# A change to a kernel

A Trainium2 kernel in raw Bass. Each change is traced through the code before it is run; then its result is given, and at the end why.

## The inputs

From the reference program:

~~~python
kernel_name = 'mk_gnn_resnorm_d1_gnn_r8_5393a1'
~~~

The reference program's inputs, by name, type and shape:

~~~text
x: float32 [6250, 128]
src: int32 [206250]
dst: int32 [206250]
edge_attr_32: float32 [206250, 32]
edge_attr_32_n2: float32 [206250, 32]
edge_weight: float32 [206250]
L0_gnn_rad_W1: float32 [32, 128]
L0_gnn_rad_b1: float32 [128]
L0_gnn_rad_W2: float32 [128, 128]
L0_gnn_rad_b2: float32 [128]
L0_gnn_sph_W1: float32 [32, 128]
L0_gnn_sph_b1: float32 [128]
L0_gnn_sph_W2: float32 [128, 128]
L0_gnn_sph_b2: float32 [128]
L0_gnn_Wq: float32 [128, 128]
L0_gnn_Wk: float32 [128, 128]
L0_gnn_Wv: float32 [128, 128]
~~~

## The kernel

This version passes the check below. Parts that the changes do not touch are left out, as marked.

~~~python
import concourse.bass as bass
from concourse import mybir
from contextlib import ExitStack
D = 128
H = 8
HD = 16
R = 32
G = 512
TG = G // 128
W = 32
NPART = 3
QW = 128 // NPART
BS, BA, LOADED = 4, 4, 32
RS, RA = 40, 44
USE_S, USE_A = 3, 4
def rows_upto(g, rate):
    return rate * g // 4
def registers(rate, block, others=0):
    most = max(rows_upto(b + block, rate) - rows_upto(b, rate) for b in range(0, 4, block))
    return -(-(others + most) // 4) * 4
QL = 2
LS, LA = registers(RS, BS, QL), registers(RA, BA)
def row_tiles(n_groups, rate, lag, taken):
    at, u, done = [], 0, 0
    while True:
        while rows_upto(done, rate) < 128 * (u + 1):
            done += 1
        fit = [g for g in (*range(done + lag, n_groups - 1), *range(done + lag - 1, done, -1))
               if g < n_groups - 1 and g not in taken]
        if not fit:
            return at
        at.append(fit[0])
        u += 1
def row_plan(n_groups):
    at_s = row_tiles(n_groups, RS, USE_S, ())
    at_a = row_tiles(n_groups, RA, USE_A, at_s)
    return at_s, at_a
NORM_LAG, NORM_GAP = 3, 8
GUESS, NEWTON = float(0x5F3759DF), 11
def norm_plan(n_nodes, n_edges, n_groups):
    at, g = [], 0
    for c in range(n_nodes // 128):
        g = max(-(-(c + 1) * 128 * n_edges // (n_nodes * G)) + NORM_LAG, g + NORM_GAP)
        if g > n_groups - 12 and g != n_groups - 4:
            break
        at.append(g)
    return at
def groups(n_edges):
    ng = -(-n_edges // G)
    return ng + (-ng) % 4
def gnn_program(nc, n_edges, xT, xN, srcT, dstT, dstB, dst0, dstQ, cutT, rowS, rowA, ef, w1, b1, w2r, w2s, b2r, b2s, wq, wk, wv, cst, lim, out):
# ... lines 52 to 55 left out
    ALU = mybir.AluOpType
    ACT = mybir.ActivationFunctionType
    AX = mybir.AxisListType
    N = xT.shape[1]
    NG = dst0.shape[0]
    T = NG * TG
    NC = -(-N // 128)
    NW = -(-N // W)
    NQ = -(-(NW * W + QW + 1) // 128) * 128
    NF = N // 128
    TAIL = N - NF * 128
    CUT = TAIL // 16 * 16
    NE = -(-n_edges // G)
    SE = TG * min(16, NG // 2)
    NP = -(-NE // 2)
    NQP = -(-NE // 4)
    assert NQ < 32768 and N >= 128
    KS, ES, DS, QS, HS, MS, OS, WS = 15, 3, 2, 4, 4, 4, 3, 6
    HX = min(7, NE - 1, SE // TG, -(-NC // 4) - 2)
# ... lines 75 to 78 left out
    KT = TG - 1
    at_n = norm_plan(N, n_edges, NE)
    use_n = {g: c for c, g in enumerate(at_n)}
    NN = len(at_n)
    LC = max(0, NE - 6)
    late = [c for c, g in enumerate(at_n) if g > NE - 12]
    left = list(range(NN, NC))
    NL = len(left)
    batches = [left[i:i + 4] for i in range(0, NL, 4)]
    assert len(batches) <= 8 and len(late) <= 1
    def gathered(g):
        return KT if g in use_s or g in use_a else TG
    kvtab = nc.dram_tensor("kvtab", [NC * 128, 2 * D], f32, kind="Internal").ap()
    qtab = nc.dram_tensor("qtab", [NQ, NPART * D], bf16, kind="Internal").ap()
    dst16 = nc.dram_tensor("dst16", [NG, G], i16, kind="Internal").ap()
    u8 = mybir.dt.uint8
    KVROW, QROW, QBYTES = 4 * 2 * D, 2 * NPART * D, 128 * 2 * D
# ... lines 96 to 99 left out
    with ctx:
        def sb(name, shape, dt):
            return ctx.enter_context(nc.sbuf_tensor(name, shape, dt))
        def sem(name):
            return nc.alloc_semaphore(name)
        sp, pool, act, dve, pe = nc.sync, nc.gpsimd, nc.scalar, nc.vector, nc.tensor
        hidden = ctx.enter_context(nc.psum_tensor("hidden", [128, 4, 512], f32))
        HB = [hidden[:, i, :] for i in range(4)]
        bank = HB + [ctx.enter_context(nc.psum_tensor(f"bank{i}", [128, 512], f32)) for i in range(4, 8)]
        WB = bank[4:6]
        QB = bank[6]
        SB = bank[7]
        accT = sb("accT", [128, NQ], f32)
        srcS = sb("srcS", [128, T], i32)
        cutS = sb("cutS", [128, T], f32)
        rel = sb("rel", [128, T], f32)
        basep = sb("basep", [128, NG], f32)
        basei = sb("basei", [1, NG], i32)
        baseq = sb("baseq", [1, 2], i32)
        npass = sb("npass", [1, 1], i32)
        cS = sb("cS", [128, 1 + W + 3 + 256 + W], f32)
        pidx = cS[:, 0:1]
        iota = cS[:, 1:1 + W]
        pmask = cS[0:3, 1 + W:4 + W]
        centre = cS[:, 4 + W:4 + W + 128]
        fold = cS[:, 4 + W + 256:4 + W + 256 + W]
        eye = cS[:, 4 + W + 128:4 + W + 256]
        W1 = sb("W1", [128, D], f32)
        W2r = sb("W2r", [D, D], f32)
        W2s = sb("W2s", [D, D], f32)
        B1 = sb("B1", [D, 2], f32)
        b2p = sb("b2p", [3, 512], bf16)
        b2f = sb("b2f", [128, D], f32)
        coef = sb("coef", [128, 2, 2 * TG * H], f32)
        ones3 = sb("ones3", [3, 128], bf16)
# ... lines 135 to 140 left out
        step = sb("step", [128, 1], f32)
        sq = sb("sq", [128, max(1, NL), D], f32)
        kvh = sb("kvh", [128, HX * TG, 2 * D], f32)
        assert BS == 4 and (NE - 1) % 4 >= 2
        rowsS = sb("rowsS", [NG // 4, LS], i32)
        rowsA = sb("rowsA", [NG // 4, 4 // BA * LA], i32)
# ... lines 147 to 154 left out
        warm = sb("warm", [128, 1], f32)
        first = sem("m_first")
        m_kv = [sem(f"m_kv{i}") for i in range(KS)]
        m_ef = [sem(f"m_ef{i}") for i in range(ES)]
        m_db = [sem(f"m_db{i}") for i in range(DS)]
        m_qw = [sem(f"m_qw{i}") for i in range(QS)]
        m_l1, m_si, m_w, m_q, m_ot, m_oh = [
            sem(f"m_{n}") for n in ("l1", "si", "w", "q", "ot", "oh")]
        m_t1, m_t2, m_rd, m_al, m_msg, m_sc, m_acc, m_up = [
            sem(f"m_{n}") for n in ("t1", "t2", "rd", "al", "msg", "sc", "acc", "up")]
        m_part, m_fold, m_bias = sem("m_part"), sem("m_fold"), sem("m_bias")
        m_cut = sem("m_cut")
        m_half, m_qc = sem("m_half"), sem("m_qc")
        m_sq, m_nw, m_y = sem("m_sq"), sem("m_nw"), sem("m_y")
        m_sd, m_rr = sem("m_sd"), sem("m_rr")
        f_t, f_sq, f_sd, f_rs, f_y = [sem(f"f_{n}") for n in ("t", "sq", "sd", "rs", "y")]
        m_out = [sem(f"m_out{i}") for i in range(2)]
        m_kvS = [sem(f"m_kvS{i}") for i in range(2)]
        m_kvA = [sem(f"m_kvA{i}") for i in range(2)]
        last = sem("m_last")
        sems = range(first.num, last.num + 1)
        f_out = sem("f_out")
        with ExitStack() as pre:
            def psb(name, shape, dt):
                return pre.enter_context(nc.sbuf_tensor(name, shape, dt))
            assert T <= ES * 2 * G and T <= DS * 4 * G
            dsti = eft[:, :, :, :].rearrange("p k a g -> p (k a g)")[:, 0:T].bitcast(i32)
            db16 = dbt[:, :, :, :].rearrange("p b a g -> p (b a g)")[:, 0:T]
            dbi = cutS[:, :].bitcast(i32)
            d0i = psb("d0i", [128, NG], i32)
            WA = psb("WA", [D, 3 * D], f32)
            KN, QN = 2 * KS, 5
            qx = psb("qx", [128, QN, 4, NPART, D], bf16)
            def kvs(b, n):
                return kvt[:, b % KN // 2, 2 * (b % 2):2 * (b % 2) + n, :]
            def qs(b):
                return qx[:, b % QN, :, :, :]
# ... lines 192 to 215 left out
            NK = -(-NC // 2)
            NQB = -(-NC // 4)
            XC = 1024
            cuts = [0, 256] + list(range(XC, N, XC))
            s_xt = [sem(f"s_xt{i}") for i in range(len(cuts))]
            def flat(t):
                return t.rearrange("n g -> (n g)").rearrange("(p c) -> p c", p=128)
            sp.dma_start(WA[:, 0:D], wk).then_inc(s_wkv, 16)
            sp.dma_start(WA[:, D:2 * D], wv).then_inc(s_wkv, 16)
            for i, c in enumerate(cuts):
                e = cuts[i + 1] if i + 1 < len(cuts) else N
                sp.dma_start(accT[:, c:e], xT[:, c:e]).then_inc(s_xt[i], 16)
            sp.dma_start(WA[:, 2 * D:3 * D], wq).then_inc(s_wq, 16)
            act.dma_start(srcS[:, 0:SE], srcT[:, 0:SE]).then_inc(s_src, 16)
# ... lines 230 to 236 left out
            act.dma_start(dsti[:, :], dstT).then_inc(s_dst, 16)
            pool.memset(accT[:, N:NQ], 0.0).then_inc(s_set, 1)
            pool.memset(ones[:, :], 1.0).then_inc(s_set, 1)
            pool.memset(ones3[:, :], 1.0).then_inc(s_set, 1)
# ... lines 241 to 249 left out
            def pair(c):
                lo = c // 2 * 2
                return lo * 128, min(2, NC - lo)
            def nodes(c):
                lo, k = pair(c)
                return accT[:, lo:lo + k * 128].rearrange("p (m a) -> p a m", a=k)[:, c % 2, :]
            def xload(c):
                lo, k = pair(c)
                return max(i for i, a in enumerate(cuts) if a <= min(lo + k * 128 - 1, N - 1))
# ... lines 259 to 261 left out
            for c in range(NC):
# ... lines 263 to 272 left out
                if c == NC * 11 // 16:
                    pe.wait_ge(s_bad, 1)
                    pe.matmul(SB[:, 0:1], ones[:, :], mm[:, 4:5], start=True, stop=True).then_inc(s_badp, 1)
            act.wait_ge(s_eps, 1)
            act.activation(warm[:, :], eps[:, :], ACT.Silu)
            for b in range(NK):
# ... lines 279 to 282 left out
                act.activation(kvs(b, n), HB[b % 3][:, 0:n * 256].rearrange("p (a f) -> p a f", a=n),
                               ACT.Copy).then_inc(s_kvc, 1)
            dch = [0]
            def link(ins):
                dch[0] += 1
                ins.then_inc(s_d, 1)
                dve.wait_ge(s_d, dch[0])
            def grouped(t):
                return t.rearrange("p (g t) -> p g t", t=TG)
            def spread(t):
                return t[:, :].rearrange("p (g a) -> p g a", a=1).broadcast_to([128, NG, TG])
            def pairs(t):
                return t[:, 0:NG].rearrange("p (u k) -> p u k", k=2)
            def first_of_pair(t):
                return pairs(t)[:, :, 0:1].broadcast_to([128, NG // 2, 2])
# ... lines 298 to 315 left out
            link(dve.tensor_scalar(mm[0:1, 8:9], mm[0:1, 7:8], 0.0, None, ALU.is_lt))
            dve.tensor_tensor(mm[0:1, 4:5], mm[0:1, 4:5], mm[0:1, 8:9], ALU.add).then_inc(s_bad, 1)
            dve.tensor_tensor(b2f[:, :], b2w[:, 0:D], b2w[:, D:2 * D], ALU.add).then_inc(s_w1, 1)
            bs, br_, bt = b2w[0:3, 2 * D:3 * D], b2w[0:3, 3 * D:4 * D], b2t[:, :]
            link(dve.tensor_tensor(bs, b2w[0:3, 0:D], b2w[0:3, D:2 * D], ALU.add))
# ... lines 321 to 337 left out
            dve.tensor_tensor(grouped(rel[:, :]), grouped(dsti[:, :]), spread(base), ALU.subtract).then_inc(s_win, 1)
            dve.tensor_scalar(pairs(basep), first_of_pair(base), pidx, None, ALU.add).then_inc(s_win, 1)
            dve.tensor_copy(basei[:, :], base[0:1, :]).then_inc(s_win, 1)
            dve.tensor_scalar(baseq[:, :], base[0:1, 0:2], float(QROW), None, ALU.mult).then_inc(s_win, 1)
            nkv, nqo = [0] * KN, [0] * QN
# ... lines 343 to 352 left out
            def features(q, signal):
                sp.dma_start(eft[:, q % ES, :, :], ef[2 * q:2 * q + 2, :, :].rearrange("a p g -> p a g")
                             ).then_inc(signal, 16)
            def destinations(b, signal):
                sp.dma_start(dbt[:, b % DS, :, :].rearrange("p a g -> p (a g)"),
                             dst16[4 * b:4 * b + 4, :].rearrange("(o a) g -> o (a g)", o=1)
                             .broadcast_to([128, 4 * G])).then_inc(signal, 16)
            def features_landed(q):
                return 16 * sum(i % ES == q % ES for i in range(1, q + 1))
            def destinations_landed(b):
                return 16 * sum(i % DS == b % DS for i in range(1, b + 1))
            XB = [HB[3], QB]
            PB = [(HB[0], HB[1]), (HB[2], SB)]
            def turn(h):
                pe.wait_ge(s_xg[h], 16 * TG)
                if h >= 2:
                    pe.wait_ge(s_xc, h - 1)
                for t in range(TG):
                    m = pe.matmul(XB[h % 2][:, t * 128:(t + 1) * 128], kvh[:, h * TG + t, 0:D], eye,
                                  start=True, stop=True)
                m.then_inc(s_xp, 1)
            def project(h):
                pe.wait_ge(s_xc, h + 1)
                if h >= 2:
                    pe.wait_ge(s_ha, h - 1)
                    pe.wait_ge(s_hd, h - 1)
                for t in range(TG):
                    m = pe.matmul(PB[h % 2][t // 2][:, (t % 2) * 256:(t % 2 + 1) * 256],
                                  xgT[:, h % 2, t * 128:(t + 1) * 128], WA[:, 0:2 * D], start=True, stop=True)
                    if t % 2 == 1:
                        m.then_inc(s_hp, 1)
# ... lines 384 to 398 left out
            def qpart(b, i):
                return qs(b)[:, 0:min(4, NC - 4 * b), i, :]
            def qleft(t, b):
                return t[:, b % 2, 0:min(4, NC - 4 * b), :]
            def qfull(b):
                n = min(4, NC - 4 * b)
                return WB[b % 2][:, 0:n * D].rearrange("p (a f) -> p a f", a=n)
            for b in range(NQB + 1):
                if b - 1 in at_x:
                    h = at_x.index(b - 1)
                    act.wait_ge(s_xp, h + 1)
                    if h >= 2:
                        act.wait_ge(s_hp, 2 * (h - 1))
                    act.activation(xgT[:, h % 2, :], XB[h % 2][:, :], ACT.Copy).then_inc(s_xc, 1)
                if b < NQB:
                    act.wait_ge(s_qp, b + 1)
                    if b >= QN:
                        act.wait_ge(s_qo[b % QN], 16 * (b // QN))
                    act.activation(qpart(b, 0), qfull(b), ACT.Copy).then_inc(s_q1, 1)
                if b >= 1:
                    act.wait_ge(s_r0, b)
                    act.activation(qpart(b - 1, 1), qleft(t1, b - 1), ACT.Copy).then_inc(s_q2, 1)
                if b == NQB // 2:
                    for i in range(KN):
                        act.wait_ge(s_kvo[i], nkv[i])
                if b - 3 in at_x:
                    h = at_x.index(b - 3)
                    act.wait_ge(s_hp, 2 * h + 1)
                    act.activation(kvh[:, h * TG:h * TG + 2, :], PB[h % 2][0][:, :].rearrange("p (a f) -> p a f", a=2),
                                   ACT.Copy).then_inc(s_ha, 1)
            for b in range(NQB + 1):
                if b < NQB:
# ... lines 431 to 488 left out
            for eng in (act, dve):
                eng.wait_ge(s_zo, 16 * len(range(NC * 128, NQ, 128)))
                for i in range(QN):
                    eng.wait_ge(s_qo[i], nqo[i])
# ... lines 493 to 501 left out
            pe.wait_ge(s_ha, HX)
            pe.wait_ge(s_hd, HX)
            pe.wait_ge(s_xc, HX)
            sp.wait_ge(s_win, 4)
            pe.wait_ge(s_w1, 5)
            act.wait_ge(s_w1, 5)
            pe.wait_ge(s_par, n_par)
            dve.wait_ge(s_set, 3)
        oh = sb("oh", [128, WS, TG, W], f32)
        part = sb("part", [128, 2, D], f32)
        partn = sb("partn", [128, 2, 2 * D], f32)
        hs = sb("hs", [128, HS, 2, G], f32)
        t2 = sb("t2", [128, TG, D], f32)
        msg = sb("msg", [128, MS, TG, D], f32)
        dve_base = [dve.alloc_register(f"dve_base{i}") for i in range(4)]
        sp_block = [sp.alloc_register(f"sp_block{i}") for i in range(LS)]
        sp_base, sp_row = sp_block[0:QL], sp_block[QL:LS]
        act_row = [act.alloc_register(f"act_row{i}") for i in range(LA)]
        with nc.Fori(0, passes):
            def start_of(reg, last):
                return bass.RuntimeValue.of_register_unchecked(reg, min_val=0, max_val=last)
            def kv_row(reg):
                return kv_bytes[bass.ds(start_of(reg, (N - 1) * KVROW), KVROW)].rearrange("(o f) -> o f", o=1)
            def sp_load(g):
                for a in range(0, LS, LOADED):
                    e = min(LS, a + LOADED)
                    sp.load(sp_block[a:e], rowsS[g // 4:g // 4 + 1, a:e])
            def sp_rows(g):
                for r in range(rows_upto(g, RS), rows_upto(g + 1, RS)):
                    u, p = r // 128, r % 128
                    if u < len(at_s):
                        if p == 0 and u >= 2:
                            sp.wait_ge(m_msg, at_s[u - 2] + 1)
                        sp.dma_start(kvS[p:p + 1, u % 2, :].bitcast(u8), kv_row(sp_row[r - rows_upto(g // BS * BS, RS)])
                                     ).then_inc(m_kvS[u % 2], 16)
            def query_rows(u, reg):
                if u >= QS:
                    sp.wait_ge(m_q, 2 * (u - QS) + 2)
                at = start_of(reg, NQ * QROW - QBYTES)
                sp.dma_start(qwt[:, u % QS, :].bitcast(u8),
                             q_bytes[bass.ds(at, QBYTES)].rearrange("(n f) -> n f", n=128)
                             ).then_inc(m_qw[u % QS], 16)
            def store(c):
                sp.wait_ge(m_y, c + 1)
                sp.dma_start(out[c * 128:(c + 1) * 128, :], partn[:, c % 2, D:2 * D]).then_inc(m_out[c % 2], 16)
            def rows(b):
                return sq[:, 4 * b:4 * b + len(batches[b]), :]
            def columns(b):
                return slice(batches[b][0], batches[b][-1] + 1)
            for i in range(QN):
                sp.wait_ge(s_qo[i], nqo[i])
            sp.wait_ge(s_zo, 16 * len(range(NC * 128, NQ, 128)))
            sp.load(sp_base, baseq[0:1, 0:QL])
            query_rows(0, sp_base[0])
            features(1, m_ef[1])
            for g in range(NE):
                if g % BS == 0:
                    sp_load(g)
                if g % 2 == 0 and g + 2 < NE:
                    query_rows(g // 2 + 1, sp_base[g // 2 % 2])
                b, q = g // 4 + 1, g // 4 + 2
                if b < NQP and (g == 0 or g % 4 == 2 and b >= 2):
                    if b >= DS:
                        sp.wait_ge(m_ot, 4 * (b - DS + 1))
                    destinations(b, m_db[b % DS])
                if g % 4 == 3 and q < NQP:
                    if q >= ES:
                        sp.wait_ge(m_l1, 8 * (q - ES + 1))
# ... lines 570 to 594 left out
            for i in range(2):
                sp.wait_ge(m_out[i], 16 * len(range(i, NN, 2)))
            for g in range(HX, NE):
                if g == SE // TG:
# ... lines 599 to 606 left out
            def l1(p):
                q = p // 2
                if q == 0:
                    pe.wait_ge(s_ef0, 16)
                else:
                    pe.wait_ge(m_ef[q % ES], features_landed(q))
                for i in range(2 * min(2, NE - 2 * p)):
                    if p >= 1:
                        pe.wait_ge(m_si, 2 * (p - 1) + i % 2 + 1)
                    pe.matmul(HB[i][:, :], W1[32 * i:32 * i + 32, :], eft[32 * i:32 * i + 32, q % ES, p % 2, :],
                              start=True, stop=True).then_inc(m_l1, 1)
            def gq(g):
                if g == 0:
                    pe.wait_ge(s_q3, NQB)
                    pe.wait_ge(s_tab, 48)
                if g >= 1:
                    pe.wait_ge(m_t2, g)
                pe.wait_ge(m_qw[g // 2 % QS], 16 * (g // 2 // QS + 1))
                pe.wait_ge(m_ot, g + 1)
                for t in range(TG):
                    m = pe.matmul(QB[:, t * D:(t + 1) * D], ot[:, g % OS, t * 128:(t + 1) * 128],
                                  qwt[:, g // 2 % QS, :], start=True, stop=True)
                m.then_inc(m_q, 1)
            def l2(g):
                pe.wait_ge(m_si, 2 * (g // 2) + 2)
                if g >= 2:
                    pe.wait_ge(m_bias, g - 1)
                for j, w2 in ((0, W2r), (1, W2s)):
                    for t in range(TG):
                        m = pe.matmul(WB[g % 2][:, t * D:(t + 1) * D], hs[:, g % HS, j, t * 128:(t + 1) * 128],
                                      w2[:, :], start=(g < 2 and j == 0 and t == 0), stop=(g >= 2 and j == 1),
                                      skip_group_check=True)
                if g < 2:
                    m = pe.matmul(WB[g % 2][:, :], ones3[:, :], b2p[:, :], start=False, stop=True,
                                  skip_group_check=True)
                m.then_inc(m_w, 1)
            def strips(g):
                return HB[NE - 1 - g] if g >= NE - 3 else SB
            def scat(g):
                pe.wait_ge(m_msg, g + 1)
                if g >= NE - 3:
                    pe.wait_ge(m_si, 2 * NP)
                elif g >= 1:
                    pe.wait_ge(m_acc, g)
                for t in range(TG):
                    m = pe.matmul(strips(g)[32 * t:32 * t + W, 0:D], oh[:, g % WS, t, :], msg[:, g % MS, t, :],
                                  start=True, stop=True)
                if g in use_n:
                    c = use_n[g]
                    m = pe.matmul(strips(g)[:, D:2 * D], accT[:, c * 128:(c + 1) * 128], centre,
                                  start=True, stop=True)
                m.then_inc(m_sc, 1)
            def scat_whole(g):
                pe.wait_ge(m_oh, g + 2)
                pe.wait_ge(m_half, 1)
                for t in range(TG):
                    if t == TG // 2:
                        pe.wait_ge(m_msg, g + 1)
                    m = pe.matmul(strips(g)[:, 2 * D:2 * D + W], msg[:, g % MS, t, :], oh[:, g % WS, t, :],
                                  start=(t == 0), stop=(t == TG - 1))
                m.then_inc(m_sc, 1)
            def parts(g):
                if g in use_n:
                    return partn[:, use_n[g] % 2, 0:D]
                return part[:, g % 2, :]
            def fold_tiles(g):
                pe.wait_ge(m_part, g + 1)
                pe.matmul(strips(g)[:, 2 * D:2 * D + W], parts(g), fold,
                          start=True, stop=True).then_inc(m_fold, 1)
            l1(0)
            for g in range(NE):
                if 3 <= g < NE - 2:
                    scat(g - 3)
                l2(g)
                if g == NE - 2:
                    scat(g - 3)
                    gq(g)
                if g == NE - 1:
                    gq(g)
                    scat(g - 3)
                if g >= 3:
                    fold_tiles(g - 3)
                if g < NE - 2:
                    gq(g)
                if g % 2 == 0 and g // 2 + 1 < NP:
                    l1(g // 2 + 1)
            scat(NE - 3)
            scat(NE - 2)
            fold_tiles(NE - 3)
            fold_tiles(NE - 2)
            scat_whole(NE - 1)
            pe.wait_ge(m_acc, NE)
            for b, cs in enumerate(batches):
                for j, c in enumerate(cs):
                    m = pe.matmul(bank[b][:, j * D:(j + 1) * D], accT[:, c * 128:(c + 1) * 128], centre,
                                  start=True, stop=True)
                m.then_inc(f_t, 1)
            def tiles(t):
                return t.rearrange("p (t f) -> p t f", t=TG)
            qlast = t1[:, NE % 2, :, :]
            def silu(p):
                n = min(2, NE - 2 * p)
                if p == 0:
                    act.wait_ge(s_tab, 48)
                if 2 * p + n > HS:
                    act.wait_ge(m_w, 2 * p + n - HS)
                act.wait_ge(m_l1, 4 * p + 2 * n)
                for j in range(2):
                    act.activation(hs[:, 2 * p % HS:2 * p % HS + n, j, :],
                                   hidden[:, 0:2 * n, :].rearrange("p (a j) f -> p a j f", j=2)[:, :, j, :],
                                   ACT.Silu, bias=B1[:, j:j + 1]).then_inc(m_si, 1)
            def bias(g):
                act.wait_ge(m_t1, g - 1)
                act.activation(tiles(WB[g % 2][:, :]),
                               b2f[:, :].rearrange("p (a f) -> p a f", a=1).broadcast_to([128, TG, D]),
                               ACT.Copy).then_inc(m_bias, 1)
            def act_rows_upto(g):
                return rows_upto(g, RA)
            def act_rows(g):
                for at, a, e in ((0, 0, min(LA, LOADED)), (2, LOADED, LA)):
                    if g % BA == at and a < e:
                        act.load(act_row[a:e], rowsA[g // BA:g // BA + 1, a:e])
                for r in range(act_rows_upto(g), act_rows_upto(g + 1)):
                    u, p = r // 128, r % 128
                    if u < len(at_a):
                        if p == 0 and u >= 2:
                            act.wait_ge(m_msg, at_a[u - 2] + 1)
                        act.dma_start(kvA[p:p + 1, u % 2, :].bitcast(u8), kv_row(act_row[r - rows_upto(g // BA * BA, RA)])
                                      ).then_inc(m_kvA[u % 2], 16)
            def square(c):
                g = at_n[c]
                act.wait_ge(m_part, g + 1)
                if c >= 1:
                    act.wait_ge(m_sq, c)
                act.activation(sq[:, 0, :], partn[:, c % 2, D:2 * D], ACT.Square, scale=D ** -0.5,
                               accum_out=ss[:, c:c + 1]).then_inc(m_sq, 1)
            def scale(c):
                act.wait_ge(m_nw, NEWTON * (c + 1))
                scale_by(c)
            def scale_by(c):
                act.activation(partn[:, c % 2, D:2 * D], partn[:, c % 2, D:2 * D], ACT.Copy,
                               scale=rs[:, c:c + 1]).then_inc(m_y, 1)
            def late_collect(g):
                act.wait_ge(m_sc, g + 1)
                if g >= 2:
                    act.wait_ge(m_fold, g - 1)
                if g in use_n:
                    c = use_n[g]
                    if c >= 2:
                        act.wait_ge(m_out[c % 2], 16 * (c // 2))
                    act.activation(partn[:, c % 2, :], strips(g)[:, 0:2 * D], ACT.Copy).then_inc(m_part, 1)
                else:
                    act.activation(part[:, g % 2, :], strips(g)[:, 0:D], ACT.Copy).then_inc(m_part, 1)
            for g in range(NE + 12):
                if g < NE and g % 2 == 0:
                    silu(g // 2)
                if 2 <= g < NE:
                    bias(g)
                if g - 5 in use_n and use_n[g - 5] not in late:
                    square(use_n[g - 5])
                if g - 12 in use_n and use_n[g - 12] not in late:
                    scale(use_n[g - 12])
                if g < NE:
                    act_rows(g)
                if g == min(3, NE - 1):
                    act.dma_start(cutS[:, SE:T], cutT[:, SE:T]).then_inc(m_cut, 16)
                if LC <= g - 4 < NE - 1:
                    late_collect(g - 4)
                if g == NE - 1:
                    act.activation(rooted[:, :], eps[:, :], ACT.Sqrt)
                    act.wait_ge(m_q, NE)
                    act.wait_ge(m_t2, NE - 1)
                    act.activation(qlast[:, :, :], tiles(QB[:, :]), ACT.Copy).then_inc(m_qc, 1)
                if g - 5 in use_n and use_n[g - 5] in late:
                    c = use_n[g - 5]
                    square(c)
                    act.wait_ge(m_sq, c + 1)
                    act.activation(var[:, c:c + 1], ss[:, c:c + 1], ACT.Sqrt, bias=eps[:, :]).then_inc(m_sd, 1)
                if g - 12 in use_n and use_n[g - 12] in late:
                    act.wait_ge(m_rr, 1)
                    scale_by(use_n[g - 12])
            for b, cs in enumerate(batches):
                act.wait_ge(f_t, b + 1)
                for j, c in enumerate(cs):
                    m = act.activation(rows(b)[:, j, :], bank[b][:, j * D:(j + 1) * D], ACT.Square,
                                       accum_out=ss[:, c:c + 1])
                m.then_inc(f_sq, 1)
                act.wait_ge(f_sq, b + 1)
                act.activation(var[:, columns(b)], ss[:, columns(b)], ACT.Sqrt, bias=eps[:, :],
                               scale=1.0 / D).then_inc(f_sd, 1)
            for b, cs in enumerate(batches):
                if cs[-1] == NF and CUT:
# ... lines 799 to 802 left out
            def window_T(g):
                b = g // 4
                if b == 0:
                    dve.wait_ge(s_db0, 16)
                else:
                    dve.wait_ge(m_db[b % DS], destinations_landed(b))
                if g >= OS:
                    dve.wait_ge(m_q, g - OS + 1)
                dve.tensor_scalar(ot[:, g % OS, :], dbt[:, b % DS, g % 4, :], basep[:, g:g + 1], None,
                                  ALU.is_equal).then_inc(m_ot, 1)
            def window(g):
                if g >= WS:
                    dve.wait_ge(m_sc, g - WS + 1)
                dve.tensor_tensor(oh[:, g % WS, :, :],
                                  iota.rearrange("p (a w) -> p a w", a=1).broadcast_to([128, TG, W]),
                                  rel[:, g * TG:(g + 1) * TG].rearrange("p (t a) -> p t a", a=1)
                                  .broadcast_to([128, TG, W]), ALU.is_equal).then_inc(m_oh, 1)
            def weigh_window(g):
                dve.wait_ge(m_oh, g + 1)
                dve.tensor_tensor(oh[:, g % WS, :, :], oh[:, g % WS, :, :],
                                  cutS[:, g * TG:(g + 1) * TG].rearrange("p (t a) -> p t a", a=1)
                                  .broadcast_to([128, TG, W]), ALU.mult).then_inc(m_oh, 1)
            def windows_upto(g):
                return min(NE, g + 1 + min(2, max(0, g - (NE - 8) + 1)))
            def collect(g):
                dve.wait_ge(m_sc, g + 1)
                if g >= 2:
                    dve.wait_ge(m_fold, g - 1)
                if g in use_n:
                    c = use_n[g]
                    if c >= 2:
                        dve.wait_ge(m_out[c % 2], 16 * (c // 2))
                    dve.tensor_copy(partn[:, c % 2, :], strips(g)[:, 0:2 * D]).then_inc(m_part, 1)
                else:
                    dve.tensor_copy(part[:, g % 2, :], strips(g)[:, 0:D]).then_inc(m_part, 1)
            def first_guess(c):
                v, r = var[:, c:c + 1], rs[:, c:c + 1]
                dve.wait_ge(m_sq, c + 1)
                dve.tensor_scalar(v, ss[:, c:c + 1], 1e-5, None, ALU.add).then_inc(m_nw, 1)
                dve.wait_ge(m_nw, NEWTON * c + 1)
                dve.tensor_scalar(r.bitcast(i32), v.bitcast(i32), -0.5, GUESS, ALU.mult, ALU.add).then_inc(m_nw, 1)
            def refine(c, i):
                v, r = var[:, c:c + 1], rs[:, c:c + 1]
                n = NEWTON * c + 2 + 3 * i
                dve.wait_ge(m_nw, n)
                dve.tensor_scalar(step[:, :], r, r, v, ALU.mult, ALU.mult).then_inc(m_nw, 1)
                dve.wait_ge(m_nw, n + 1)
                dve.tensor_scalar(step[:, :], step[:, :], -0.5, 1.5, ALU.mult, ALU.add).then_inc(m_nw, 1)
                dve.wait_ge(m_nw, n + 2)
                dve.tensor_scalar(r, r, step[:, :], None, ALU.mult).then_inc(m_nw, 1)
            def accumulate(g):
                if g % 4 == 0:
                    dve.load(dve_base, basei[0:1, g:g + 4])
                at = dve.snap(dve_base[g % 4], min_val=0, max_val=NQ - W)
                dve.wait_ge(m_fold, g + 1)
                if g >= 1:
                    dve.wait_ge(m_acc, g)
                dve.tensor_tensor(accT[:, bass.ds(at, W)], accT[:, bass.ds(at, W)], strips(g)[:, 2 * D:2 * D + W],
                                  ALU.add).then_inc(m_acc, 1)
            def accumulate_whole(g):
                if g % 4 == 0:
                    dve.load(dve_base, basei[0:1, g:g + 4])
                at = dve.snap(dve_base[g % 4], min_val=0, max_val=NQ - W)
                dve.wait_ge(m_acc, g)
                dve.wait_ge(m_sc, g + 1)
                dve.scalar_tensor_tensor(accT[:, bass.ds(at, W)], strips(g)[:, 2 * D:2 * D + W], 1.0 / 64,
                                         accT[:, bass.ds(at, W)], ALU.mult, ALU.add).then_inc(m_acc, 1)
            def kv_rows(g):
                if g < HX:
                    return kvh[:, g * TG:(g + 1) * TG, :]
                return kvt[:, (g - HX) % KS, :, :]
            def kv_parts(g):
                rows = kv_rows(g)
                if g in use_s:
                    return (0, KT, rows[:, 0:KT, :]), (KT, TG, kvS[:, use_s[g] % 2:use_s[g] % 2 + 1, :])
                if g in use_a:
                    return (0, KT, rows[:, 0:KT, :]), (KT, TG, kvA[:, use_a[g] % 2:use_a[g] % 2 + 1, :])
                return ((0, TG, rows),)
            def alpha(g):
                return coef[:, g % 2, 0:TG * H]
            def cut_alpha(g):
                return coef[:, g % 2, TG * H:2 * TG * H]
# ... lines 885 to 887 left out
            for g in range(NE - 1):
# ... lines 889 to 901 left out
                if 3 <= g < NE - 2:
                    accumulate(g - 3)
                if g + 2 < NE:
                    window_T(g + 2)
                if g - 5 in use_n:
                    first_guess(use_n[g - 5])
                for i in range(3):
                    if g - 6 - i in use_n:
                        refine(use_n[g - 6 - i], i)
                dve.wait_ge(m_t1, g + 1)
                dve.wait_ge(m_q, g + 1)
                dve.tensor_tensor(t2[:, :, :], tiles(QB[:, :]), t1[:, s, :, :], ALU.mult).then_inc(m_t2, 1)
                dve.wait_ge(m_t2, g + 1)
                dve.tensor_reduce(alpha(g),
                                  t2[:, :, :].rearrange("p t (h d) -> p (t h) d", h=H),
                                  AX.X, ALU.add).then_inc(m_rd, 1)
                for k in range(windows_upto(g - 1) if g else 0, windows_upto(g)):
                    window(k)
                if 0 <= g - 2 < LC:
                    collect(g - 2)
                if g >= NE - 2:
                    accumulate(g - 3)
                if g == SE // TG:
                    dve.wait_ge(m_cut, 16)
                dve.wait_ge(m_rd, g + 1)
                dve.tensor_tensor(cut_alpha(g).rearrange("p (t h) -> p t h", h=H),
                                  alpha(g).rearrange("p (t h) -> p t h", h=H),
                                  cutS[:, g * TG:(g + 1) * TG].rearrange("p (t a) -> p t a", a=1)
                                  .broadcast_to([128, TG, H]), ALU.mult).then_inc(m_al, 1)
                dve.wait_ge(m_al, g + 1)
                for a, b, kv in kv_parts(g):
                    m = dve.tensor_tensor(msg[:, g % MS, a:b, :].rearrange("p t (h d) -> p t h d", h=H),
                                          kv[:, :, D:2 * D].rearrange("p t (h d) -> p t h d", h=H),
                                          cut_alpha(g)[:, a * H:b * H].rearrange("p (t h a) -> p t h a", h=H, a=1)
                                          .broadcast_to([128, b - a, H, HD]), ALU.mult)
                m.then_inc(m_msg, 1)
            def head_sums(g, a, b):
                return dve.tensor_reduce(alpha(g)[:, a * H:b * H],
                                         t2[:, a:b, :].rearrange("p t (h d) -> p (t h) d", h=H), AX.X, ALU.add)
            def weighted(g, a, b):
                return dve.tensor_tensor(msg[:, g % MS, a:b, :].rearrange("p t (h d) -> p t h d", h=H),
                                         kv_rows(g)[:, a:b, D:2 * D].rearrange("p t (h d) -> p t h d", h=H),
                                         alpha(g)[:, a * H:b * H].rearrange("p (t h a) -> p t h a", h=H, a=1)
                                         .broadcast_to([128, b - a, H, HD]), ALU.mult)
# ... lines 946 to 949 left out
            dve.tensor_tensor(wq, wq, qlast, ALU.mult).then_inc(m_t1, 1)
            accumulate(NE - 4)
            dve.wait_ge(m_t1, g + 1)
            dve.wait_ge(m_kv[(g - HX) % KS], 16 * sum(gathered(i) for i in range(HX + (g - HX) % KS, g + 1, KS)))
# ... lines 954 to 957 left out
            weighted(g, 0, TG // 2).then_inc(m_half, 1)
            head_sums(g, TG // 2, TG).then_inc(m_rd, 1)
            dve.wait_ge(m_rd, g + 2)
            weighted(g, TG // 2, TG).then_inc(m_msg, 1)
            accumulate(NE - 3)
            accumulate(NE - 2)
            for c in late:
                dve.wait_ge(m_sd, 1)
                dve.reciprocal(rs[:, c:c + 1], var[:, c:c + 1]).then_inc(m_rr, 1)
            accumulate_whole(NE - 1)
            dve.wait_ge(m_acc, NE)
            for b, cs in enumerate(batches):
                n = len(cs)
                dve.wait_ge(f_sd, b + 1)
                dve.reciprocal(rs[:, columns(b)], var[:, columns(b)]).then_inc(f_rs, 1)
                dve.wait_ge(f_rs, b + 1)
                dve.tensor_tensor(rows(b), bank[b][:, 0:n * D].rearrange("p (a f) -> p a f", a=n),
                                  rs[:, columns(b)].rearrange("p (c a) -> p c a", a=1).broadcast_to([128, n, D]),
                                  ALU.mult).then_inc(f_y, 1)
            last_start = 4 * ((NE - 1) // 4)
            pool.wait_ge(m_ot, NE)
            pool.tensor_scalar(basep[:, :], basep[:, :], float(W), None, ALU.add).then_inc(m_up, 1)
            pool.wait_ge(m_oh, NE)
            pool.tensor_scalar(rel[:, :], rel[:, :], -float(W), None, ALU.add).then_inc(m_up, 1)
            pool.wait_ge(m_up, 1)
            pool.wait_ge(m_q, NE)
            pool.wait_ge(m_acc, last_start + 1)
            pool.tensor_scalar(basei[:, :], basei[:, :], float(W), None, ALU.add).then_inc(m_up, 1)
            pool.tensor_scalar(baseq[:, :], basep[0:1, 0:2], float(QROW), None, ALU.mult).then_inc(m_up, 1)
            pool.tensor_scalar(rowsS[:, 0:QL], rowsS[:, 0:QL], float(W * QROW), None, ALU.add).then_inc(m_up, 1)
            pool.wait_ge(m_up, 5)
            for i in range(KS):
# ... lines 990 to 994 left out
def kernel(x, src, dst, edge_attr_32, edge_attr_32_n2, edge_weight, L0_gnn_rad_W1, L0_gnn_rad_b1, L0_gnn_rad_W2,
           L0_gnn_rad_b2, L0_gnn_sph_W1, L0_gnn_sph_b1, L0_gnn_sph_W2, L0_gnn_sph_b2, L0_gnn_Wq, L0_gnn_Wk, L0_gnn_Wv):
    import numpy as np
    import concourse.bacc as bacc
    from concourse.bass_utils import run_bass_kernel_spmd
    n_nodes, n_edges = x.shape[0], src.shape[0]
    ng = groups(n_edges)
    pad = ng * G - n_edges
    def arr(a):
        return np.ascontiguousarray(a)
    def edge_cols(a, mode):
        a = np.pad(arr(a), (0, pad), mode=mode)
        return arr(a.reshape(ng * TG, 128).T)
    def feat(a):
        a = np.pad(arr(a), ((0, pad), (0, 0)))
        return a.reshape(ng, G, R).transpose(0, 2, 1)
    cst = np.zeros((128, 1 + W + 3 + 256 + W), np.float32)
    cst[:, 0] = np.arange(128) // NPART
    cst[:, 1:1 + W] = np.arange(W)
    cst[0:3, 1 + W:4 + W] = np.eye(3)
    cst[:, 4 + W:4 + W + 128] = np.eye(128) - 1.0 / D
    cst[:, 4 + W + 128:4 + W + 256] = np.eye(128)
    cst[:, 4 + W + 256:] = np.tile(np.eye(W), (128 // W, 1)) / 64.0
    w1 = np.concatenate([arr(L0_gnn_rad_W1), arr(L0_gnn_sph_W1)] * 2, 0)
    dst_pad = np.pad(arr(dst), (0, pad), mode="edge")
    src_tiles = np.pad(arr(src), (0, pad)).reshape(ng, TG, 128)
    def row_table(at, rate, block, others=0):
        flat = np.zeros(rows_upto(ng, rate), src_tiles.dtype)
        flat[:128 * len(at)] = src_tiles[at, TG - 1].reshape(-1)
        table = np.zeros((ng // block, registers(rate, block, others)), src_tiles.dtype)
        for b in range(ng // block):
            rows = flat[rows_upto(b * block, rate):rows_upto((b + 1) * block, rate)]
            table[b, others:others + len(rows)] = rows
        return table.reshape(ng // 4, -1)
    def norm_limits(n_nodes, n_edges, ng):
        limit = np.zeros((1, ng), np.float32)
        for c, g in enumerate(norm_plan(n_nodes, n_edges, -(-n_edges // G))):
            limit[0, g:] = 128 * (c + 1)
        return limit
# ... lines 1034 to 1051 left out
    args = {n: nc.dram_tensor(f"in_{n}", a.shape, mybir.dt.from_np(a.dtype), kind="ExternalInput").ap()
            for n, a in data.items()}
    out = nc.dram_tensor("out_0", (n_nodes, D), mybir.dt.float32, kind="ExternalOutput").ap()
# ... lines 1055 to 1058 left out
~~~

## The check

Each version is built for the chip and then run in the instruction-level simulator with its race detector on. The run must end, and the outputs must be finite and agree with the reference within bounds. A version can fail by a data race, a semaphore race, a deadlock, NaN or inf, wrong values, a read of memory that it has not written, or a refusal by the build. The simulator fills memory that was never written with NaN and refuses most reads of bytes that still belong to an earlier tile. The race detector takes semaphore waits and drains, with what follows from them, as order. Queue order serves between TensorE's matmuls and transposes, except in the row-tile case below; on another engine it does not order a compute instruction's write after an earlier compute instruction's read, whatever the distance. It also counts as data races, when nothing orders them, two engines on one PSUM bank and 32-partition quadrant, reads included; two matmuls from different row tiles of one tiling mode into one bank and quadrant; and two Pool instructions in which different Q7 cores both read or both write the same 16 partitions, the cores being counted from each operand's start partition. A wait on an engine's compute instruction covers its earlier compute instructions. Most reads of SBUF or PSUM bytes last written under another tensor's name are refused, padding included.

## Change 1, to the kernel above

~~~diff
--- before.py
+++ after.py
@@ -117,12 +117,11 @@
         basei = sb("basei", [1, NG], i32)
         baseq = sb("baseq", [1, 2], i32)
         npass = sb("npass", [1, 1], i32)
-        cS = sb("cS", [128, 1 + W + 3 + 256 + W], f32)
+        cS = sb("cS", [128, 1 + W + 3 + 256], f32)
         pidx = cS[:, 0:1]
         iota = cS[:, 1:1 + W]
         pmask = cS[0:3, 1 + W:4 + W]
         centre = cS[:, 4 + W:4 + W + 128]
-        fold = cS[:, 4 + W + 256:4 + W + 256 + W]
         eye = cS[:, 4 + W + 128:4 + W + 256]
         W1 = sb("W1", [128, D], f32)
         W2r = sb("W2r", [D, D], f32)
@@ -162,7 +161,7 @@
             sem(f"m_{n}") for n in ("l1", "si", "w", "q", "ot", "oh")]
         m_t1, m_t2, m_rd, m_al, m_msg, m_sc, m_acc, m_up = [
             sem(f"m_{n}") for n in ("t1", "t2", "rd", "al", "msg", "sc", "acc", "up")]
-        m_part, m_fold, m_bias = sem("m_part"), sem("m_fold"), sem("m_bias")
+        m_part, m_bias = sem("m_part"), sem("m_bias")
         m_cut = sem("m_cut")
         m_half, m_qc = sem("m_half"), sem("m_qc")
         m_sq, m_nw, m_y = sem("m_sq"), sem("m_nw"), sem("m_y")
@@ -508,8 +507,7 @@
             pe.wait_ge(s_par, n_par)
             dve.wait_ge(s_set, 3)
         oh = sb("oh", [128, WS, TG, W], f32)
-        part = sb("part", [128, 2, D], f32)
-        partn = sb("partn", [128, 2, 2 * D], f32)
+        partn = sb("partn", [128, 2, D], f32)
         hs = sb("hs", [128, HS, 2, G], f32)
         t2 = sb("t2", [128, TG, D], f32)
         msg = sb("msg", [128, MS, TG, D], f32)
@@ -543,7 +541,7 @@
                              ).then_inc(m_qw[u % QS], 16)
             def store(c):
                 sp.wait_ge(m_y, c + 1)
-                sp.dma_start(out[c * 128:(c + 1) * 128, :], partn[:, c % 2, D:2 * D]).then_inc(m_out[c % 2], 16)
+                sp.dma_start(out[c * 128:(c + 1) * 128, :], partn[:, c % 2, :]).then_inc(m_out[c % 2], 16)
             def rows(b):
                 return sq[:, 4 * b:4 * b + len(batches[b]), :]
             def columns(b):
@@ -642,6 +640,8 @@
                 m.then_inc(m_w, 1)
             def strips(g):
                 return HB[NE - 1 - g] if g >= NE - 3 else SB
+            def sums(g):
+                return strips(g)[:, 2 * D:2 * D + W]
             def scat(g):
                 pe.wait_ge(m_msg, g + 1)
                 if g >= NE - 3:
@@ -649,8 +649,8 @@
                 elif g >= 1:
                     pe.wait_ge(m_acc, g)
                 for t in range(TG):
-                    m = pe.matmul(strips(g)[32 * t:32 * t + W, 0:D], oh[:, g % WS, t, :], msg[:, g % MS, t, :],
-                                  start=True, stop=True)
+                    m = pe.matmul(sums(g), msg[:, g % MS, t, :], oh[:, g % WS, t, :],
+                                  start=(t == 0), stop=(t == TG - 1))
                 if g in use_n:
                     c = use_n[g]
                     m = pe.matmul(strips(g)[:, D:2 * D], accT[:, c * 128:(c + 1) * 128], centre,
@@ -662,17 +662,9 @@
                 for t in range(TG):
                     if t == TG // 2:
                         pe.wait_ge(m_msg, g + 1)
-                    m = pe.matmul(strips(g)[:, 2 * D:2 * D + W], msg[:, g % MS, t, :], oh[:, g % WS, t, :],
+                    m = pe.matmul(sums(g), msg[:, g % MS, t, :], oh[:, g % WS, t, :],
                                   start=(t == 0), stop=(t == TG - 1))
                 m.then_inc(m_sc, 1)
-            def parts(g):
-                if g in use_n:
-                    return partn[:, use_n[g] % 2, 0:D]
-                return part[:, g % 2, :]
-            def fold_tiles(g):
-                pe.wait_ge(m_part, g + 1)
-                pe.matmul(strips(g)[:, 2 * D:2 * D + W], parts(g), fold,
-                          start=True, stop=True).then_inc(m_fold, 1)
             l1(0)
             for g in range(NE):
                 if 3 <= g < NE - 2:
@@ -684,16 +676,12 @@
                 if g == NE - 1:
                     gq(g)
                     scat(g - 3)
-                if g >= 3:
-                    fold_tiles(g - 3)
                 if g < NE - 2:
                     gq(g)
                 if g % 2 == 0 and g // 2 + 1 < NP:
                     l1(g // 2 + 1)
             scat(NE - 3)
             scat(NE - 2)
-            fold_tiles(NE - 3)
-            fold_tiles(NE - 2)
             scat_whole(NE - 1)
             pe.wait_ge(m_acc, NE)
             for b, cs in enumerate(batches):
@@ -734,29 +722,23 @@
                         act.dma_start(kvA[p:p + 1, u % 2, :].bitcast(u8), kv_row(act_row[r - rows_upto(g // BA * BA, RA)])
                                       ).then_inc(m_kvA[u % 2], 16)
             def square(c):
-                g = at_n[c]
-                act.wait_ge(m_part, g + 1)
+                act.wait_ge(m_part, c + 1)
                 if c >= 1:
                     act.wait_ge(m_sq, c)
-                act.activation(sq[:, 0, :], partn[:, c % 2, D:2 * D], ACT.Square, scale=D ** -0.5,
+                act.activation(sq[:, 0, :], partn[:, c % 2, :], ACT.Square, scale=D ** -0.5,
                                accum_out=ss[:, c:c + 1]).then_inc(m_sq, 1)
             def scale(c):
                 act.wait_ge(m_nw, NEWTON * (c + 1))
                 scale_by(c)
             def scale_by(c):
-                act.activation(partn[:, c % 2, D:2 * D], partn[:, c % 2, D:2 * D], ACT.Copy,
+                act.activation(partn[:, c % 2, :], partn[:, c % 2, :], ACT.Copy,
                                scale=rs[:, c:c + 1]).then_inc(m_y, 1)
             def late_collect(g):
+                c = use_n[g]
                 act.wait_ge(m_sc, g + 1)
-                if g >= 2:
-                    act.wait_ge(m_fold, g - 1)
-                if g in use_n:
-                    c = use_n[g]
-                    if c >= 2:
-                        act.wait_ge(m_out[c % 2], 16 * (c // 2))
-                    act.activation(partn[:, c % 2, :], strips(g)[:, 0:2 * D], ACT.Copy).then_inc(m_part, 1)
-                else:
-                    act.activation(part[:, g % 2, :], strips(g)[:, 0:D], ACT.Copy).then_inc(m_part, 1)
+                if c >= 2:
+                    act.wait_ge(m_out[c % 2], 16 * (c // 2))
+                act.activation(partn[:, c % 2, :], strips(g)[:, D:2 * D], ACT.Copy).then_inc(m_part, 1)
             for g in range(NE + 12):
                 if g < NE and g % 2 == 0:
                     silu(g // 2)
@@ -770,7 +752,7 @@
                     act_rows(g)
                 if g == min(3, NE - 1):
                     act.dma_start(cutS[:, SE:T], cutT[:, SE:T]).then_inc(m_cut, 16)
-                if LC <= g - 4 < NE - 1:
+                if g - 4 in use_n and g - 4 >= LC:
                     late_collect(g - 4)
                 if g == NE - 1:
                     act.activation(rooted[:, :], eps[:, :], ACT.Sqrt)
@@ -825,16 +807,11 @@
             def windows_upto(g):
                 return min(NE, g + 1 + min(2, max(0, g - (NE - 8) + 1)))
             def collect(g):
+                c = use_n[g]
                 dve.wait_ge(m_sc, g + 1)
-                if g >= 2:
-                    dve.wait_ge(m_fold, g - 1)
-                if g in use_n:
-                    c = use_n[g]
-                    if c >= 2:
-                        dve.wait_ge(m_out[c % 2], 16 * (c // 2))
-                    dve.tensor_copy(partn[:, c % 2, :], strips(g)[:, 0:2 * D]).then_inc(m_part, 1)
-                else:
-                    dve.tensor_copy(part[:, g % 2, :], strips(g)[:, 0:D]).then_inc(m_part, 1)
+                if c >= 2:
+                    dve.wait_ge(m_out[c % 2], 16 * (c // 2))
+                dve.tensor_copy(partn[:, c % 2, :], strips(g)[:, D:2 * D]).then_inc(m_part, 1)
             def first_guess(c):
                 v, r = var[:, c:c + 1], rs[:, c:c + 1]
                 dve.wait_ge(m_sq, c + 1)
@@ -854,16 +831,8 @@
                 if g % 4 == 0:
                     dve.load(dve_base, basei[0:1, g:g + 4])
                 at = dve.snap(dve_base[g % 4], min_val=0, max_val=NQ - W)
-                dve.wait_ge(m_fold, g + 1)
                 if g >= 1:
                     dve.wait_ge(m_acc, g)
-                dve.tensor_tensor(accT[:, bass.ds(at, W)], accT[:, bass.ds(at, W)], strips(g)[:, 2 * D:2 * D + W],
-                                  ALU.add).then_inc(m_acc, 1)
-            def accumulate_whole(g):
-                if g % 4 == 0:
-                    dve.load(dve_base, basei[0:1, g:g + 4])
-                at = dve.snap(dve_base[g % 4], min_val=0, max_val=NQ - W)
-                dve.wait_ge(m_acc, g)
                 dve.wait_ge(m_sc, g + 1)
                 dve.scalar_tensor_tensor(accT[:, bass.ds(at, W)], strips(g)[:, 2 * D:2 * D + W], 1.0 / 64,
                                          accT[:, bass.ds(at, W)], ALU.mult, ALU.add).then_inc(m_acc, 1)
@@ -917,7 +886,7 @@
                                   AX.X, ALU.add).then_inc(m_rd, 1)
                 for k in range(windows_upto(g - 1) if g else 0, windows_upto(g)):
                     window(k)
-                if 0 <= g - 2 < LC:
+                if g - 2 in use_n and g - 2 < LC:
                     collect(g - 2)
                 if g >= NE - 2:
                     accumulate(g - 3)
@@ -964,7 +933,7 @@
             for c in late:
                 dve.wait_ge(m_sd, 1)
                 dve.reciprocal(rs[:, c:c + 1], var[:, c:c + 1]).then_inc(m_rr, 1)
-            accumulate_whole(NE - 1)
+            accumulate(NE - 1)
             dve.wait_ge(m_acc, NE)
             for b, cs in enumerate(batches):
                 n = len(cs)
@@ -1008,13 +977,12 @@
     def feat(a):
         a = np.pad(arr(a), ((0, pad), (0, 0)))
         return a.reshape(ng, G, R).transpose(0, 2, 1)
-    cst = np.zeros((128, 1 + W + 3 + 256 + W), np.float32)
+    cst = np.zeros((128, 1 + W + 3 + 256), np.float32)
     cst[:, 0] = np.arange(128) // NPART
     cst[:, 1:1 + W] = np.arange(W)
     cst[0:3, 1 + W:4 + W] = np.eye(3)
     cst[:, 4 + W:4 + W + 128] = np.eye(128) - 1.0 / D
     cst[:, 4 + W + 128:4 + W + 256] = np.eye(128)
-    cst[:, 4 + W + 256:] = np.tile(np.eye(W), (128 // W, 1)) / 64.0
     w1 = np.concatenate([arr(L0_gnn_rad_W1), arr(L0_gnn_sph_W1)] * 2, 0)
     dst_pad = np.pad(arr(dst), (0, pad), mode="edge")
     src_tiles = np.pad(arr(src), (0, pad)).reshape(ng, TG, 128)
~~~

### Trace

1. The hunks in order.
- `cS` loses W columns and the view `fold` goes.
- `m_fold` is removed.
- `part` is removed; `partn` shrinks to [128, 2, D].
- `store` reads `partn[:, c % 2, :]`.
- `sums(g)` names columns 256:288 of `strips(g)`.
- `scat` accumulates four matmuls into `sums(g)`, `msg` stationary and `oh` moving.
- `scat_whole` uses the name `sums`.
- `parts`, `fold_tiles` and their calls go.
- `square` waits `m_part >= c + 1`; `square` and `scale_by` use the narrower `partn`.
- `late_collect` and `collect` run only for `g in use_n`, copy `strips(g)[:, D:2 * D]` and lose the `m_fold` wait.
- `accumulate` loses its `m_fold` wait and takes the body of `accumulate_whole`.
- The host table `cst` loses the fold columns.

2. Shapes and values. `msg[:, s, t, :]` is [128, 128] and `oh[:, s, t, :]` is [128, 32], so the output is [128 features, 32 nodes], summed over t. The old path formed oh^T·msg per tile and folded it with eye/64, which is the same sum over 64; `1.0 / 64` now supplies that factor. `cS` and `cst` both have 1+32+3+256 = 292 columns, and `eye` ends at 292. The operands are SBUF f32 with a PSUM output, and `scalar_tensor_tensor` takes one PSUM input. All are legal.

3. Accumulation flags. The t=0 matmul has `start=True`, t=1..3 add, and only afterwards does the `centre` matmul start on columns 128:256 of the same bank. The Trainium skill, page "PSUM — Partial Sum Buffer", states that such a start clears bits and leaves data. The group is already finished, so columns 256:288 survive. Both ranges read later are written by `scat(g)` itself.

4. Count of `m_part`. It now rises once per normalised chunk, in the order of c because `at_n` ascends. `square(c)` waiting for c+1 matches, provided the DVE increments precede the single late ACT increment. `late_collect` waits `m_sc >= NE-3`, which follows `m_acc` increments issued after every earlier `collect` on DVE, and a wait on an engine's compute instruction covers its earlier compute instructions. The count is sound.

5. DVE users of SB for an ordinary group. In DVE trip g the order is `accumulate(g - 3)`, then later `collect(g - 2)`. So `collect(k)` is in trip k+2 and `accumulate(k)` in trip k+3. For k = 12: `collect(12)` waits `m_sc >= 13`, `accumulate(12)` waits `m_acc >= 12` and `m_sc >= 13`, and `scat(13)` waits `m_acc >= 13`. That wait covers `collect(12)` as an earlier DVE instruction, so TensorE's next write to SB is ordered after both reads. Both readers are one engine, so no bank conflict arises there.

6. The centre matmul against the write to `accT`. `scat(g)` reads `accT[:, c*128:(c+1)*128]` after `m_acc >= g`, and `accumulate(g)` writes `accT` after `m_sc >= g + 1`, which rides on the centre matmul. Ordered in both directions.

7. Reuse of `partn`. `collect` for c ≥ 2 waits on `m_out[c % 2]`, which follows `m_y`, `m_nw` and `m_sq`. These waits keep their values and hold the slot.

8. Waits lost with `fold_tiles`. The old chain was collect(g) → `m_part` → `fold_tiles(g)` → `m_fold` → `accumulate(g)` → `m_acc` → `scat(g+1)`. For g ≥ LC = NE-6 the collector is ACT, and this chain was the line that ordered ACT's read of the bank before DVE's read and before the next scatter. Does any such g still have a collect? `norm_plan` breaks when `g > n_groups - 12 and g != n_groups - 4`, so the only candidate is g = NE-4, the `late` chunk. It satisfies `g - 4 >= LC` in ACT trip NE.

9. The late chunk by hand, g = NE-4. `strips(NE-4)` is SB, since NE-4 < NE-3. PE issues `scat(NE-4)` in trip NE-1 and raises `m_sc` to NE-3. ACT runs `act.wait_ge(m_sc, g + 1)`, the `m_out` wait, and then reads `SB[:, 128:256]` on all 128 partitions. DVE runs `accumulate(NE - 4)` after the loop: `m_acc >= NE-4`, `m_sc >= NE-3`, then reads `SB[:, 256:288]` on all 128 partitions. Both are released by the same increment, in one bank and all four quadrants. The check counts two engines on a bank and quadrant as a race, reads included.

10. Does another wait order the pair? ACT first: before `accumulate(NE - 4)` DVE needs `qlast`, signalled by `m_qc` in ACT trip NE-1, which precedes `late_collect` in trip NE and so does not cover it. `m_bias`, `m_si` are earlier still; `m_sd` follows the late copy but DVE waits for it only after `accumulate(NE - 2)`. DVE first: ACT waits on `m_sc >= NE-3`, which implies only `m_acc >= NE-4`, that is `accumulate(NE-5)`; `m_t2 >= NE-1` comes from DVE trip NE-2, before the access; `m_out` belongs to chunk c-2, finished many groups earlier. ACT's `m_rr` wait is in trip NE+8. No printed line orders the two reads. Lines 946 to 949 are left out and precede the access, and the diff adds no `m_part` wait on DVE.

11. Is `late` non-empty for this input? N and the edge count are in the inputs: 6250 and 206250. With proportional placement, chunk c lands at (c+1)·128·E/(N·512) + 3 rounded up, and equals NE-4 only when the uncovered nodes amount to about 7 groups, or when the gap of 8 leads there: a chunk at exactly NE-12 gives NE-4 by `g + NORM_GAP`. The clause `g != n_groups - 4`, the semaphores `m_sd` and `m_rr`, and the separate Sqrt path exist for exactly one position, which indicates that this input reaches it.

12. Remaining places. Groups NE-3, NE-2, NE-1 use HB[2], HB[1], HB[0] after `m_si >= 2 * NP`, and no collect occurs there now, so DVE is their only reader. SB is not written after `scat(NE-4)` unless eight batches exist, and that write follows `m_acc >= NE` only. `accumulate(NE - 1)` has the same body as before. Deadlock: `accumulate(k)` in DVE trip k+3 needs `scat(k)` in PE trip k+3, which needs `m_msg >= k+1` and `m_acc >= k`, both earlier; waits were only removed or moved to earlier events. `oh` and `msg` reuse hangs on `m_sc`, still attached to the last matmul. SBUF use falls. The calls to `store` are among the lines left out.

13. Weighing. Values, flags, counts and initialisation close. The one open item is step 9: ACT's `late_collect(NE-4)` and DVE's `accumulate(NE-4)` read bank SB with no order once `m_fold` is gone. It is unordered on every schedule if a chunk sits at NE-4, and absent otherwise, in which case the version should pass. The dedicated late path makes its presence the likelier case, so a PSUM bank race near the end of the first pass is expected.

Verdict before the run: it fails with a data race (chance of passing: 17 in 100).

### Result

The version failed with a data race.

~~~text
PsumBankConflict: PSUM bank conflict (core 0): DVE READ(bank7) and the earlier Activation READ(bank7) both use PSUM bank 7, partitions 0-31, and nothing orders them: the earlier instruction is Activation instruction #5330 and engine DVE is only synchronized with Activation instructions through #5328.
Prior Instruction I-28555 : ACT Activation wait:S[m_out1]>=368 out=[dt.float32@partn_set+128:[[256, 128], [1, 128]]] in=[dt.float32@bank7_set+128:[[512, 128], [1, 128]], 0, 1, 0] func=ActivationFunctionType.Copy  update:S[m_part]++1
Current Instruction I-40465 : DVE TensorScalarPtr out=[dt.float32@accT_set:R[DVE_tmp_40463][[6400, 128], [1, 32]]] in=[dt.float32@bank7_set+256:[[512, 128], [1, 32]], 0.015625, dt.float32@accT_set:R[DVE_tmp_40463][[6400, 128], [1, 32]]] op0=AluOpType.mult reverse0=False op1=AluOpType.add reverse1=False apply_transpose=False is_tensor_scalar_addr=False is_scalar_tensor_tensor=True is_tensor_tensor_scan=False negate_second_output=False  update:S[m_acc]++1
  F
~~~

## Trying a fix

Step 9 found it. The earlier Activation #5330, which updates `m_part`, is `late_collect(NE-4)`; the DVE read of bank7 from column 256 is `accumulate(NE - 4)`, and DVE knows Activation only through #5328. A repair must make that accumulate wait for the late copy's `m_part` count.

~~~diff
--- before.py
+++ after.py
@@ -835,4 +835,6 @@
                     dve.wait_ge(m_acc, g)
                 dve.wait_ge(m_sc, g + 1)
+                if g in use_n and g >= LC:
+                    dve.wait_ge(m_part, use_n[g] + 1)
                 dve.scalar_tensor_tensor(accT[:, bass.ds(at, W)], strips(g)[:, 2 * D:2 * D + W], 1.0 / 64,
                                          accT[:, bass.ds(at, W)], ALU.mult, ALU.add).then_inc(m_acc, 1)
~~~

The count `use_n[g] + 1` includes the late copy, so DVE reads bank 7 only after it, and `m_acc` carries that order onward. The copy needs `m_sc >= NE-3`, hence only `accumulate(NE-5)`, and the old `m_fold` chain imposed the same direction, so a cycle is unlikely. `m_part` has one increment per chunk, with the ACT one last. The remaining risk is a second fault in the end of the pass or the left-out lines, so passing is likely. Chance of passing: 89 in 100.

The patched version passed the check.

The run confirms that the wait orders both reads within the simulator; the patched version was not run on a chip. It cures the fault and restores only the order that the old chain gave, giving up just the forbidden overlap. "A repair must make that accumulate wait" is too strong: making ACT's copy wait for `m_acc >= NE-3` would also separate the two reads. The printed lines show no second place to mend.

## Why change 1 failed

The Trainium skill, page "PSUM — Partial Sum Buffer", gives the rule: two engines must not use one bank and quadrant at once, reads and disjoint columns included. By that page, reads that collide on a chip end the run with status 1004, and the colliding readers mostly get wrong data; neither version was run on a chip. Before the change, the fold matmul between the copy and the accumulate kept them apart.

The trace in hindsight. Steps 8 to 10 decided it, and they hold: they traced the lost order to the pair of reads that collided.

Step 11 inferred that a late chunk exists. The message settles it: ACT's wait of 368 on `m_out1` is `16 * (c // 2)` with c odd, so the late chunk is 47. Step 10 left open whether the omitted lines 946 to 949 order the pair; the run shows that they do not. Step 12's remark on later writes to `SB` covers one pass of `nc.Fori`, whose closing lines are left out, as are the `store` calls. The trace named no second fault, and the patched version, with the one added wait, passed.

To carry over. When a change removes an intermediate stage together with its semaphore, list the pairs that the chain ordered indirectly, above all ScalarE and VectorE reads of one PSUM bank in tail iterations where the copying engine differs. Two readers on different engines released by the same producer increment are not ordered with each other by that increment, and disjoint columns of one bank and quadrant do not make their overlap safe.
